# A change to a kernel

A Trainium2 kernel in raw Bass. Each change is traced through the code before it is run; then its result is given, and at the end why.

## The inputs

The reference program's inputs, by name, type and shape:

~~~text
x: float32 [16, 128, 128]
fside_BxSxS_0: float32 [16, 128, 128]
itok_B_0_5: int32 [16]
itok_B_0_2: int32 [16]
itok_B_0_7: int32 [16]
L0_cond_braak_embed: float32 [6, 128]
L0_attn_Wq: float32 [128, 128]
L0_attn_Wk: float32 [128, 128]
L0_attn_Wv: float32 [128, 128]
L0_attn_Wo: float32 [128, 128]
L0_cond2_Wi0: float32 [5, 128, 512]
L0_cond2_Wi1: float32 [5, 128, 512]
L0_cond2_Wo: float32 [5, 512, 128]
L0_cond2_sWi0: float32 [128, 512]
L0_cond2_sWi1: float32 [128, 512]
L0_cond2_sWo: float32 [512, 128]
L0_cond2_g0: float32 [256, 128]
L0_cond2_g1: float32 [128, 2]
L0_ffn_Wg: float32 [128, 8]
L0_ffn_bg: float32 [8]
L0_ffn_We: float32 [8, 128, 128]
L0_ffn_be: float32 [8, 128]
L1_cond_W1: float32 [128, 32]
L1_cond_b1: float32 [32]
L1_cond_v: float32 [32]
L1_attn_Wq: float32 [128, 128]
L1_attn_Wk: float32 [128, 128]
L1_attn_Wv: float32 [128, 256]
L1_attn_Wg: float32 [128, 256]
L1_attn_Wo: float32 [256, 128]
L1_attn_gn_weight: float32 [64]
L1_cond2_weight: float32 [8, 128, 128]
L1_cond2_bias: float32 [8, 128]
L1_ffn_w1: float32 [512, 128]
L1_ffn_b1: float32 [512]
L1_ffn_w2: float32 [128, 512]
L1_ffn_b2: float32 [128]
~~~

## The kernel

This version passes the check below. Parts that the changes do not touch are left out, as marked.

~~~python
from contextlib import ExitStack
import concourse.bass as bass
from concourse import mybir
F32 = mybir.dt.float32
BF16 = mybir.dt.bfloat16
F16 = mybir.dt.float16
FP8 = mybir.dt.float8e4
I32 = mybir.dt.int32
ALU = mybir.AluOpType
ACT = mybir.ActivationFunctionType
AX = mybir.AxisListType.X
P = 128
B = 16
NEG = -1.0e30
H0, DH0 = 16, 8
HQ = 4
QUARTERS = H0 // HQ
E0, FF = 5, 512
FC = FF // P
NE = 8
A1 = 32
H1, DV1 = 4, 64
VD = H1 * DV1
def ge(eng, sem, count):
    if isinstance(count, int) and count <= 0:
        return
    eng.wait_ge(sem, count)
def apart(eng, passed):
    eng.sem_inc(passed, 1)
def row(t):
    return slice(t, t + 1) if isinstance(t, int) else bass.ds(t, 1)
def steps(eng, lag, step):
    head = (lag + 3) // 2 * 2
    for t in range(head):
        step(t, t % 2, t // 2)
    with eng.Fori(head // 2, B // 2) as k:
        step(2 * k, 0, k)
        step(2 * k + 1, 1, k)
    for t in range(B, B + lag):
        step(t, t % 2, t // 2)
def live(t, lag):
    return not isinstance(t, int) or 0 <= t - lag < B
def layer0_attention(nc, D, on, after):
    sb, sem, bank, xx, ident, idx = on.sb, on.sem, on.bank, on.xx, on.ident, on.idx
    eb = sb("eb", [P, B, P])
    kt = sb("kt", [P, B, P])
    vs = sb("vs", [P, 2, P])
    wqk = sb("wqk", [P, 4, P])
    wv = sb("wv", [P, P])
    wo = sb("wo", [P, P])
    rope0 = sb("rope0", [P, 4, P])
    own = sb("own", [P, HQ])
    identb = sb("identb", [P, P], BF16)
    causal = sb("causal", [P, HQ, P], BF16)
    causalf = sb("causalf", [P, P])
    a_bf = sem("a_bf")
    qts = sb("qts", [P, 2, P])
    nmc = sb("nmc", [P, 2])
    pc = sb("pc", [P, 2, P])
    sumc = sb("sumc", [P, 2])
    rc = sb("rc", [P, 2])
    pn = sb("pn", [P, 2, P])
    pts = sb("pts", [P, 2, P])
    yts = sb("yts", [P, 2, P])
    rtmp = sb("rtmp", [P, 4, P])
    qkr = sb("qkr", [P, 2, 2, P])
    kbd = sb("kbd", [P, 2, HQ, P])
    va = sb("va", [P, 2, H0, DH0 + 1])
    nmh = sb("nmh", [P, 2, HQ])
    ph = sb("ph", [P, 2, HQ, P])
    pth = sb("pth", [P, 2, HQ, P])
    rh = sb("rh", [P, H0])
    ao = sb("ao", [P, P])
    aot = sb("aot", [P, P])
    s_idx, s_ident, s_x, s_xt = sem("s_idx"), sem("s_ident"), sem("s_x"), sem("s_xt")
    s_eb, s_kt, s_wqk, s_wvo, s_rope0, s_small0 = (sem(n) for n in (
        "s_eb", "s_kt", "s_wqk", "s_wvo", "s_rope0", "s_small0"))
    (a_ones, a_qt, a_s, a_max, a_exp, a_rec, a_pn, a_ptp, a_pt, a_ytp, a_yt, a_qk, a_vp, a_v, a_rt, a_rope, a_kbd,
     a_hs, a_hm, a_he, a_ht, a_hev_d, a_hev_a, a_pv, a_rh, a_ao, a_atp, a_aot, a_ow, a_x) = (sem(n) for n in (
         "a_ones", "a_qt", "a_s", "a_max", "a_exp", "a_rec", "a_pn", "a_ptp", "a_pt", "a_ytp", "a_yt", "a_qk", "a_vp",
         "a_v", "a_rt", "a_rope", "a_kbd", "a_hs", "a_hm", "a_he", "a_ht", "a_hev_d", "a_hev_a", "a_pv", "a_rh", "a_ao",
         "a_atp", "a_aot", "a_ow", "a_x"))
    s_vs = [sem("s_vs0"), sem("s_vs1")]
    block = nc.Block()
    with block:
        @block.sync
        def _(sp):
            sp.dma_start(idx[:, :, :], D["idx"]).then_inc(s_idx, 16)
            sp.dma_start(xx[:, 1], D["xt"]).then_inc(s_xt, 16)
            sp.dma_start(kt[:, :, :], D["kt"]).then_inc(s_kt, 16)
            sp.wait_ge(s_idx, 16)
            with sp.Fori(0, B) as b:
                stage = sp.value_load(idx[0:1, 0, bass.ds(b, 1)], min_val=0, max_val=5)
                sp.dma_start(eb[:, bass.ds(b, 1), :].rearrange("p o s -> p (o s)"),
                             D["braak"][bass.ds(stage, 1), :].to_broadcast([P, P])).then_inc(s_eb, 16)
            sp.dma_start(ident[:, :], D["ident"]).then_inc(s_ident, 16)
            sp.dma_start(wqk[:, :, :], D["wqk"]).then_inc(s_wqk, 16)
            sp.dma_start(wv[:, :], D["wv"]).then_inc(s_wvo, 16)
            sp.dma_start(wo[:, :], D["wo"]).then_inc(s_wvo, 16)
            sp.dma_start(rope0[:, :, :], D["rope0"]).then_inc(s_rope0, 16)
            sp.dma_start(own[:, :], D["own"]).then_inc(s_small0, 16)
            sp.dma_start(causalf[:, :], D["causal"]).then_inc(s_small0, 16)
            sp.dma_start(xx[:, 0], D["x"]).then_inc(s_x, 16)
            def step(t, p, k):
                ge(sp, a_ytp, t - 1)
                sp.dma_start(vs[:, p, :], D["v"][row(t)].rearrange("o t d -> (o t) d")).then_inc(s_vs[p], 16)
            steps(sp, 0, step)
            after(sp)
        @block.gpsimd
        def _(pool):
            pool.memset(va[:, :, :, DH0:DH0 + 1], 1.0).then_inc(a_ones, 1)
            pool.wait_ge(s_small0, 32)
            def step(t, p, k):
                ge(pool, a_rope, t + 1)
                ge(pool, a_hs, 4 * (t - 1))
                apart(pool, on.passed_pool)
                for j in range(HQ):
                    ins = pool.tensor_scalar(kbd[:, p, j, :], qkr[:, p, 1, :], own[:, j:j + 1], 1.0, ALU.mult, ALU.mult)
                ins.then_inc(a_kbd, 1)
            steps(pool, 0, step)
        @block.tensor
        def _(pe):
            pe.wait_ge(s_kt, 16)
            pe.wait_ge(s_ident, 16)
            pe.wait_ge(s_wqk, 16)
            pe.wait_ge(s_wvo, 32)
            pe.wait_ge(a_bf, 2)
            pe.wait_ge(a_ones, 1)
            def scores(h, ph_, g):
                n = 4 * h + g
                b = bank[3 + g % 2]
                ge(pe, a_he, n - 1)
                if g == 0:
                    ge(pe, a_kbd, h + 1)
                pe.matmul(b, qkr[32 * g:32 * g + 32, ph_, 0, :], kbd[32 * g:32 * g + 32, ph_, :, :],
                          start=True, stop=False)
                pe.matmul(b, identb[:, :], causal[:, :, :], start=False, stop=True).then_inc(a_hs, 1)
            def turn(h, g):
                n = 4 * h + g
                b = bank[5 + g % 2]
                ge(pe, a_he, n + 1)
                ge(pe, a_hev_d if g % 2 == 0 else a_hev_a, 2 * h + g // 2)
                for j in range(HQ):
                    ins = pe.transpose(b[:, j * P:(j + 1) * P], ph[:, g % 2, j, :], ident[:, :])
                ins.then_inc(a_ht, 1)
            def weigh(h, ph_, g):
                ge(pe, a_hev_d if g % 2 == 0 else a_hev_a, 2 * h + g // 2 + 1)
                if g == 0:
                    ge(pe, a_v, h + 1)
                    ge(pe, a_x, h)
                for j in range(HQ):
                    k = HQ * g + j
                    ins = pe.matmul(bank[7][:, k * 9:k * 9 + 9], pth[:, g % 2, j, :], va[:, ph_, k, :],
                                    start=True, stop=True)
                ins.then_inc(a_pv, 1)
            def step(t, p, k):
                c, h, o = t, t - 1, t - 2
                q = 1 - p
                if live(t, 1):
                    scores(h, q, 0)
                if live(t, 0):
                    ge(pe, a_qt, c + 1)
                    ge(pe, a_yt, c)
                    pe.matmul(bank[0][:, 0:P], qts[:, p, :], kt[:, row(c), :], start=True, stop=True).then_inc(a_s, 1)
                if live(t, 1):
                    scores(h, q, 1)
                if live(t, 2):
                    ge(pe, a_ao, o + 1)
                    pe.transpose(bank[7][:, 0:P], ao[:, :], ident[:, :]).then_inc(a_atp, 1)
                if live(t, 1):
                    turn(h, 0)
                if live(t, 2):
                    ge(pe, a_aot, o + 1)
                    pe.matmul(bank[7][:, 0:P], aot[:, :], wo[:, :], start=True, stop=True)
                    pe.matmul(bank[7][:, P:2 * P], wo[:, :], aot[:, :], start=True, stop=True).then_inc(a_ow, 1)
                if live(t, 0):
                    ge(pe, a_pn, c + 1)
                    pe.transpose(bank[0][:, 0:P], pn[:, p, :], ident[:, :]).then_inc(a_ptp, 1)
                if live(t, 1):
                    scores(h, q, 2)
                if live(t, 0):
                    ge(pe, a_pt, c + 1)
                    ge(pe, s_vs[p], 16 * (k + 1))
                    pe.matmul(bank[0][:, 0:P], vs[:, p, :], pts[:, p, :], start=True, stop=True).then_inc(a_ytp, 1)
                if live(t, 1):
                    turn(h, 1)
                    weigh(h, q, 0)
                    scores(h, q, 3)
                if live(t, 0):
                    ge(pe, a_yt, c + 1)
                    ge(pe, a_rt, c)
                    for j in range(4):
                        ins = pe.matmul(bank[2][:, j * P:(j + 1) * P], wqk[:, j, :], yts[:, p, :], start=True, stop=True)
                    ins.then_inc(a_qk, 1)
                    ge(pe, a_v, c)
                    pe.matmul(bank[1][:, 0:P], yts[:, p, :], wv[:, :], start=True, stop=True).then_inc(a_vp, 1)
                if live(t, 1):
                    turn(h, 2)
                    weigh(h, q, 1)
                    turn(h, 3)
                    weigh(h, q, 2)
                    weigh(h, q, 3)
            steps(pe, 2, step)
        @block.scalar
        def _(act):
            def exps(h, g):
                ge(act, a_hm, 4 * h + g + 1)
                ge(act, a_ht, 4 * h + g - 1)
                for j in range(HQ):
                    ins = act.activation(ph[:, g % 2, j, :], bank[3 + g % 2][:, j * P:(j + 1) * P], ACT.Exp,
                                         bias=nmh[:, g % 2, j:j + 1])
                ins.then_inc(a_he, 1)
            def turned(h, g):
                ge(act, a_ht, 4 * h + g + 1)
                ge(act, a_pv, 4 * h + g - 1)
                act.activation(pth[:, g % 2, :, :], bank[5 + g % 2], ACT.Copy).then_inc(a_hev_a, 1)
            act.preload_act_table(ACT.Exp)
            def step(t, p, k):
                c, h, o = t, t - 1, t - 2
                if live(t, 1):
                    exps(h, 0)
                if live(t, 0):
                    ge(act, a_max, c + 1)
                    ge(act, a_pn, c - 1)
                    act.activation(pc[:, p, :], bank[0][:, 0:P], ACT.Exp, bias=nmc[:, p:p + 1],
                                   accum_out=sumc[:, p:p + 1]).then_inc(a_exp, 1)
                if live(t, 2):
                    ge(act, a_atp, o + 1)
                    ge(act, a_ow, o)
                    act.activation(aot[:, :], bank[7][:, 0:P], ACT.Copy).then_inc(a_aot, 1)
                if live(t, 1):
                    exps(h, 1)
                if live(t, 0):
                    ge(act, a_ptp, c + 1)
                    ge(act, a_ytp, c - 1)
                    act.activation(pts[:, p, :], bank[0][:, 0:P], ACT.Copy).then_inc(a_pt, 1)
                if live(t, 1):
                    exps(h, 2)
                if live(t, 0):
                    ge(act, a_ytp, c + 1)
                    ge(act, a_vp, c - 1)
                    act.activation(yts[:, p, :], bank[0][:, 0:P], ACT.Copy).then_inc(a_yt, 1)
                if live(t, 1):
                    turned(h, 1)
                    exps(h, 3)
                if live(t, 0):
                    ge(act, a_vp, c + 1)
                    ge(act, a_pv, 4 * (c - 1))
                    act.activation(va[:, p, :, 0:DH0], bank[1][:, 0:P].rearrange("p (h d) -> p h d", h=H0),
                                   ACT.Copy).then_inc(a_v, 1)
                if live(t, 1):
                    turned(h, 3)
            steps(act, 2, step)
        @block.vector
        def _(dve):
            dve.wait_ge(s_ident, 16)
            dve.tensor_copy(identb[:, :], ident[:, :]).then_inc(a_bf, 1)
            dve.wait_ge(s_small0, 32)
            dve.tensor_copy(causal[:, :, :], causalf[:, :].unsqueeze(1).to_broadcast([P, HQ, P])).then_inc(a_bf, 1)
            dve.wait_ge(s_xt, 16)
            dve.wait_ge(s_eb, 16 * B)
            dve.wait_ge(s_rope0, 16)
            dve.wait_ge(s_x, 16)
            def maxima(h, g):
                ge(dve, a_hs, 4 * h + g + 1)
                ge(dve, a_he, 4 * h + g - 1)
                dve.tensor_reduce(nmh[:, g % 2, :], bank[3 + g % 2].rearrange("p (h k) -> p h k", h=HQ), AX, ALU.max,
                                  negate=True).then_inc(a_hm, 1)
            def turned(h, g):
                ge(dve, a_ht, 4 * h + g + 1)
                ge(dve, a_pv, 4 * h + g - 1)
                dve.tensor_copy(pth[:, g % 2, :, :], bank[5 + g % 2]).then_inc(a_hev_d, 1)
            def step(t, p, k):
                c, h, o = t, t - 1, t - 2
                if live(t, 0):
                    ge(dve, a_s, c - 1)
                    dve.tensor_tensor(qts[:, p, :], xx[:, 1, row(c), :], eb[:, row(c), :], ALU.add).then_inc(a_qt, 1)
                if live(t, 1):
                    maxima(h, 0)
                if live(t, 2):
                    ge(dve, a_pv, 4 * (o + 1))
                    ge(dve, a_atp, o)
                    av = bank[7][:, 0:H0 * 9].rearrange("p (h e) -> p h e", h=H0)
                    dve.reciprocal(rh[:, :], av[:, :, DH0:DH0 + 1]).then_inc(a_rh, 1)
                    ge(dve, a_rh, o + 1)
                    dve.tensor_tensor(ao[:, :].rearrange("p (h d) -> p h d", h=H0), av[:, :, 0:DH0],
                                      rh[:, :].unsqueeze(2).to_broadcast([P, H0, DH0]), ALU.mult).then_inc(a_ao, 1)
                if live(t, 0):
                    ge(dve, a_s, c + 1)
                    ge(dve, a_exp, c - 1)
                    dve.tensor_reduce(nmc[:, p:p + 1], bank[0][:, 0:P], AX, ALU.max, negate=True).then_inc(a_max, 1)
                if live(t, 1):
                    maxima(h, 1)
                if live(t, 0):
                    ge(dve, a_exp, c + 1)
                    dve.reciprocal(rc[:, p:p + 1], sumc[:, p:p + 1]).then_inc(a_rec, 1)
                    ge(dve, a_rec, c + 1)
                    ge(dve, a_ptp, c - 1)
                    dve.tensor_scalar(pn[:, p, :], pc[:, p, :], rc[:, p:p + 1], None, ALU.mult).then_inc(a_pn, 1)
                if live(t, 1):
                    turned(h, 0)
                if live(t, 2):
                    ge(dve, a_ow, o + 1)
                    both = xx[:, :, row(o), :]
                    dve.tensor_tensor(both, bank[7][:, 0:2 * P].rearrange("p (a n) -> p a n", a=2), both,
                                      ALU.add).then_inc(a_x, 1)
                if live(t, 1):
                    maxima(h, 2)
                    maxima(h, 3)
                if live(t, 0):
                    ge(dve, a_qk, c + 1)
                    ge(dve, a_rope, c)
                    dve.tensor_tensor(rtmp[:, :, :], bank[2].rearrange("p (j s) -> p j s", j=4), rope0[:, :, :],
                                      ALU.mult).then_inc(a_rt, 1)
                    ge(dve, a_rt, c + 1)
                    ge(dve, a_hs, 4 * (c - 1))
                    ge(dve, a_kbd, c - 1)
                    dve.tensor_tensor(qkr[:, p, :, :], rtmp[:, 0:4:2, :], rtmp[:, 1:4:2, :], ALU.add).then_inc(a_rope, 1)
                if live(t, 1):
                    turned(h, 2)
            steps(dve, 2, step)
def layer0_gated_ffn(nc, D, on):
    sb, sem, bank, xx, idx, load = on.sb, on.sem, on.bank, on.xx, on.idx, on.load
    ewi = sb("ewi", [P, 2, 2, FF])
# ... lines 325 to 344 left out
    with nc.Block() as block:
        @block.sync
        def _(sp):
            def step(t, p, k):
                ge(sp, b_dn[0], t - 1)
                e = sp.value_load(idx[0:1, 1, row(t)], min_val=0, max_val=E0 - 1)
                sp.dma_start(ewi[:, p, 0, :], D["ewi0"][bass.ds(e, 1)].rearrange("o d f -> (o d) f")).then_inc(s_ew[p], 16)
                sp.dma_start(ewi[:, p, 1, :], D["ewi1"][bass.ds(e, 1)].rearrange("o d f -> (o d) f")).then_inc(s_ew[p], 16)
                sp.dma_start(ewo[:, p, :, :], D["ewo"][bass.ds(e, 1)].rearrange("o p c d -> (o p) c d")).then_inc(s_ew[p], 16)
            steps(sp, 0, step)
        @block.tensor
        def _(pe):
# ... lines 357 to 370 left out
            def step(t, p, k):
                if live(t, 0):
                    up(t, 1, load["swi"])
                if live(t, 1):
                    ge(pe, b_est, t - 2)
                    down(t - 1, 1 - p, 0, ewo[:, 1 - p])
                if live(t, 0):
                    ge(pe, s_ew[p], 48 * (k + 1))
                    up(t, 0, ewi[:, p])
                if live(t, 1):
                    down(t - 1, 1 - p, 1, load["swo"])
            steps(pe, 1, step)
            pe.wait_ge(b_est, B)
            pe.matmul(bank[6][:, 0:B], load["g0"][:, 0, :], est[:, 0, :, 0], start=True, stop=False)
            pe.matmul(bank[6][:, 0:B], load["g0"][:, 1, :], est[:, 1, :, 0], start=False, stop=True).then_inc(b_g, 1)
            pe.wait_ge(b_relu, 1)
            pe.matmul(bank[7][:, 0:B], load["g1"][:, 0, :], hgate[:, :], start=True, stop=True)
            pe.matmul(bank[7][:, B:2 * B], load["g1"][:, 1, :], hgate[:, :], start=True, stop=True).then_inc(b_l, 1)
        @block.scalar
        def _(act):
            act.preload_act_table(ACT.Gelu_apprx_tanh)
            def step(t, p, k):
                for w, lag in ((1, 0), (0, 0)):
                    if live(t, lag):
                        ge(act, b_up[w], t + 1)
                        ge(act, b_hid[w], t)
                        act.activation(gel[:, w, :], bank[2 * w], ACT.Gelu_apprx_tanh).then_inc(b_gel[w], 1)
                    if w == 1 and live(t, 2):
                        o = t - 2
                        ge(act, b_dn[0], o + 1)
                        ge(act, b_dn[1], o + 1)
                        act.activation(est[:, :, row(o), :], bank[4 + p][:, 0:2 * P].rearrange("p (w s) -> p w s", w=2),
                                       ACT.Copy).then_inc(b_est, 1)
            steps(act, 2, step)
            act.preload_act_table(ACT.Exp)
            act.wait_ge(b_d, 1)
            act.activation(eg[:, :, :], dg[:, :, :], ACT.Exp).then_inc(b_e, 1)
            act.wait_ge(b_w, 1)
            for b in range(B):
                act.activation(est1[:, b, :], est[:, 1, b, :], ACT.Copy, scale=wg[:, 1, b:b + 1]).then_inc(b_sh, 1)
        @block.vector
        def _(dve):
            def step(t, p, k):
                for w in (1, 0):
                    ge(dve, b_gel[w], t + 1)
                    ge(dve, b_dn[w], t - 1)
                    dve.tensor_tensor(hid[:, p, w, :], gel[:, w, :], bank[2 * w + 1], ALU.mult).then_inc(b_hid[w], 1)
            steps(dve, 0, step)
            dve.wait_ge(b_g, 1)
            dve.tensor_scalar(hgate[:, :], bank[6][:, 0:B], 0.0, None, ALU.max).then_inc(b_relu, 1)
            dve.wait_ge(b_l, 1)
            dve.tensor_copy(lg[:, :, :], bank[7][:, 0:2 * B].rearrange("p (w b) -> p w b", w=2)).then_inc(b_lc, 1)
            dve.wait_ge(b_lc, 1)
            dve.tensor_tensor(mg[:, :], lg[:, 0, :], lg[:, 1, :], ALU.max).then_inc(b_m, 1)
            dve.wait_ge(b_m, 1)
            dve.tensor_tensor(dg[:, :, :], lg[:, :, :], mg[:, :].unsqueeze(1).to_broadcast([P, 2, B]),
# ... lines 427 to 429 left out
            dve.wait_ge(b_s, 1)
            dve.reciprocal(rg[:, :], sg[:, :]).then_inc(b_r, 1)
            dve.wait_ge(b_r, 1)
            dve.tensor_tensor(wg[:, :, :], eg[:, :, :], rg[:, :].unsqueeze(1).to_broadcast([P, 2, B]),
                              ALU.mult).then_inc(b_w, 1)
            dve.wait_ge(b_w, 1)
            for b in range(B):
                dve.wait_ge(b_sh, b + 1)
                dve.scalar_tensor_tensor(on.c2t[:, b, :], est[:, 0, b, :], wg[:, 0, b:b + 1], est1[:, b, :],
                                         ALU.mult, ALU.add).then_inc(b_c, 1)
    on.b_c = b_c
def layer0_mixture(nc, D, on):
    sb, sem, bank, xx, ident, load = on.sb, on.sem, on.bank, on.xx, on.ident, on.load
    L = sb("L", [P, B, NE])
# ... lines 444 to 479 left out
    with nc.Block() as block:
        @block.gpsimd
        def _(pool):
            def step(t, p, k):
                if live(t, 0):
                    ge(pool, c_y, t - 1)
                    pool.tensor_copy(c2s[:, p, :], on.c2t[:, row(t), :].rearrange("p o s -> p (o s)")).then_inc(c_c2, 1)
                if live(t, 2):
                    ge(pool, c_xs, t - 1)
                    pool.tensor_copy(xx[:, 0, row(t - 2), :].rearrange("p o s -> p (o s)"), xs[:, p, :]).then_inc(c_xx, 1)
            steps(pool, 2, step)
        @block.tensor
# ... lines 492 to 498 left out
            def step(t, p, k):
                if live(t, 0):
                    ge(pe, c_c2, t + 1)
                    ge(pe, c_lo, t - 1)
                    ge(pe, c_hi, t - 1)
                    for j in range(2):
                        b = bank[2 * p + j]
                        pe.matmul(b, ones3[:, :], beb[:, j * 512:(j + 1) * 512], start=True, stop=False)
                        ins = pe.matmul(b, c2s[:, p, :], load["we"][:, j * 512:(j + 1) * 512], start=False, stop=True)
                    ins.then_inc(c_y, 1)
                if live(t, 2):
                    o = t - 2
                    ge(pe, c_xs, o + 1)
                    ge(pe, c_xt, o - 1)
                    pe.transpose(bank[4 + p][:, 0:P], xs[:, p, :], ident[:, :]).then_inc(c_xp, 1)
            steps(pe, 2, step)
        @block.scalar
        def _(act):
            act.wait_ge(c_r, 1)
            act.activation(e2[:, :], dd[:, :], ACT.Exp).then_inc(c_e, 1)
            act.wait_ge(c_g, 1)
            def step(t, p, k):
                if live(t, 0):
                    ge(act, c_y, t + 1)
                    ge(act, c_ys, t - 1)
                    for e in range(4):
                        ins = act.activation(yw[:, p, e, :], bank[2 * p][:, e * P:(e + 1) * P], ACT.Copy,
                                             scale=gs[:, row(t), e:e + 1].rearrange("p o e -> p (o e)"))
                    ins.then_inc(c_lo, 1)
                if live(t, 2):
                    o = t - 2
                    ge(act, c_xp, o + 1)
                    act.activation(xx[:, 1, row(o), :], bank[4 + p][:, 0:P], ACT.Copy).then_inc(c_xt, 1)
            steps(act, 2, step)
# ... lines 533 to 618 left out
    sb, sem, bank, xx, ident, load = on.sb, on.sem, on.bank, on.xx, on.ident, on.load
# ... lines 620 to 634 left out
        def _(pool):
            def step(t, p, k):
                ge(pool, d_zp, t - 1)
                pool.tensor_copy(xd[:, p, :], xx[:, 0, row(t), :].rearrange("p o s -> p (o s)")).then_inc(d_xd, 1)
            steps(pool, 0, step)
# ... lines 640 to 706 left out
    sb, sem, bank, xx, ident, load, zt = on.sb, on.sem, on.bank, on.xx, on.ident, on.load, on.zt
# ... lines 708 to 863 left out
def layer1_quantized_ffn(nc, D, on, out):
    sb, sem, bank, xx, idx, load = on.sb, on.sem, on.bank, on.xx, on.idx, on.load
# ... lines 866 to 876 left out
    with nc.Block() as block:
        @block.sync
        def _(sp):
            def step(t, p, k):
                if live(t, 0):
                    ge(sp, f_y, t - 1)
                    e = sp.value_load(idx[0:1, 2, row(t)], min_val=0, max_val=7)
                    sp.dma_start(wsub[:, p, :], D["wsub"][bass.ds(e, 1)].rearrange("o h d -> (o h) d")).then_inc(s_ws[p], 16)
                if live(t, 2):
                    ge(sp, f_fin, t - 1)
                    sp.dma_start(out[row(t - 2)].rearrange("o s d -> (o s) d"), fin[:, p, :]).then_inc(s_out[p], 16)
            steps(sp, 2, step)
            sp.wait_ge(s_out[0], 16 * (B // 2))
            sp.wait_ge(s_out[1], 16 * (B // 2))
# ... lines 891 to 934 left out
        def _(dve):
            load.wait(dve, "quantized")
            dve.tensor_copy(wq8[:, :, :], load["w2f"][:, :, :], saturate=False).then_inc(f_q, 1)
            dve.tensor_copy(bq[:, :], load["b2f"][:, :]).then_inc(f_q, 1)
            dve.wait_ge(f_q, 2)
            def step(t, p, k):
                ge(dve, f_o, t - 1)
                ge(dve, f_fin, t - 3)
                dve.tensor_tensor(o16[:, p, :], bank[4 + p][:, 0:P], bq[:, :], ALU.add).then_inc(f_o16, 1)
                ge(dve, f_o16, t - 1)
                ge(dve, s_out[p], 16 * (k - 1))
                dve.tensor_tensor(fin[:, p, :], o16[:, p, :], xx[:, 0, row(t - 2), :].rearrange("p o s -> p (o s)"),
                                  ALU.add).then_inc(f_fin, 1)
            def lagged(t, p, k):
                if live(t, 2):
                    step(t, p, k)
            steps(dve, 2, lagged)
class Loads:
    def __init__(self, sb, sem, D):
        self.sb, self.sem, self.D, self.groups, self.sems, self.tensors = sb, sem, D, {}, {}, {}
    def add(self, group, name, shape, dt=F32):
# ... lines 956 to 959 left out
    def __getitem__(self, name):
        return self.tensors[name]
    def start(self, eng, group):
        for name in self.groups[group]:
            eng.dma_start(self.tensors[name][:], self.D[name]).then_inc(self.sems[group], 16)
    def wait(self, eng, group):
        eng.wait_ge(self.sems[group], 16 * len(self.groups[group]))
class Chip:
    pass
def build(nc, D, out, last_phase=5):
    with ExitStack() as ctx:
        on = Chip()
        on.sb = lambda name, shape, dt=F32: ctx.enter_context(nc.sbuf_tensor(name, shape, dt))
        on.sem = lambda name: ctx.enter_context(nc.semaphore(name))
        ps = ctx.enter_context(nc.psum_tensor("ps", [P, 8, 512], F32))
        on.bank = [ps[:, i, :] for i in range(8)]
        on.xx = on.sb("xx", [P, 2, B, P])
        on.ident = on.sb("ident", [P, P])
        on.idx = on.sb("idx", [1, 3, B], I32)
        on.mk = on.sb("mk", [P, B, P + 1])
        on.s_mk = on.sem("s_mk")
        on.passed_pool, on.passed_pe, on.passed_act = (on.sem(n) for n in ("passed_pool", "passed_pe", "passed_act"))
        on.c2t = on.sb("c2t", [P, B, P])
        on.zt = on.sb("zt", [P, B, P])
# ... lines 984 to 1008 left out
        load.add("quantized", "b2f", [P, P])
        def later_loads(sp):
            for group in load.groups:
                load.start(sp, group)
            with sp.Fori(0, B) as b:
                kind = sp.value_load(on.idx[0:1, 1, bass.ds(b, 1)], min_val=0, max_val=E0 - 1)
                sp.dma_start(on.mk[:, bass.ds(b, 1), :].rearrange("p o s -> p (o s)"),
                             D["masks"][bass.ds(kind, 1)].rearrange("o j l -> (o j) l")).then_inc(on.s_mk, 16)
        def phase(part, *more):
            with ExitStack() as scratch:
                on.sb = lambda name, shape, dt=F32: scratch.enter_context(nc.sbuf_tensor(name, shape, dt))
# ... lines 1020 to 1036 left out
                def _(sp):
                    for g in load.groups:
                        load.wait(sp, g)
                    sp.wait_ge(on.s_mk, 16 * B)
                    sp.dma_start(out.rearrange("b s d -> s b d"), src[:, :, :]).then_inc(s_dbg, 16)
                    sp.wait_ge(s_dbg, 16)
# ... lines 1043 to 1052 left out
    rope0 = np.stack([cos * scale, sin * scale, cos, sin], 1).astype(f)
    own = ((np.arange(P)[:, None] // DH0) % HQ == np.arange(HQ)[None]).astype(f)
    causal = np.where(np.arange(P)[None] > np.arange(P)[:, None], NEG, 0.0)
    causal = causal.astype(f)
# ... lines 1057 to 1076 left out
def layouts(i):
# ... lines 1078 to 1101 left out
    return {
        **late, "idx": np.stack([i["itok_B_0_5"], i["itok_B_0_2"], i["itok_B_0_7"]])[None],
        "x": np.transpose(i["x"], (1, 0, 2)), "xt": np.transpose(i["x"], (2, 0, 1)),
        "kt": np.transpose(i["fside_BxSxS_0"], (2, 0, 1)), "v": i["fside_BxSxS_0"],
        "braak": i["L0_cond_braak_embed"],
        "wqk": np.stack([wq, wq[:, swap], wk, wk[:, swap]], 1),
        "wv": np.transpose(i["L0_attn_Wv"]), "wo": np.transpose(i["L0_attn_Wo"]),
    }
def kernel(**inputs):
# ... lines 1111 to 1114 left out
    arrays, D = {}, {}
    for name, a in {**layouts({k: np.asarray(v) for k, v in inputs.items()}), **constants()}.items():
        a = np.ascontiguousarray(a)
        arrays[f"in_{name}"] = a
        D[name] = nc.dram_tensor(f"in_{name}", a.shape, mybir.dt.from_np(a.dtype), kind="ExternalInput").ap()
    out = nc.dram_tensor("out_0_dram", (B, P, P), F32, kind="ExternalOutput").ap()
# ... lines 1121 to 1123 left out
~~~

## The check

Each version is built for the chip and then run in the instruction-level simulator with its race detector on. The run must end, and the outputs must be finite and agree with the reference within bounds. A version can fail by a data race, a semaphore race, a deadlock, NaN or inf, wrong values, a read of memory that it has not written, or a refusal by the build. The simulator fills memory that was never written with NaN and refuses most reads of bytes that still belong to an earlier tile.

## Change 1, to the kernel above

~~~diff
--- before.py
+++ after.py
@@ -29,20 +29,21 @@
     eng.sem_inc(passed, 1)
 def row(t):
     return slice(t, t + 1) if isinstance(t, int) else bass.ds(t, 1)
-def steps(eng, lag, step):
+def steps(eng, lag, step, ahead=0):
     head = (lag + 3) // 2 * 2
+    last = (B - ahead) // 2 * 2
     for t in range(head):
         step(t, t % 2, t // 2)
-    with eng.Fori(head // 2, B // 2) as k:
+    with eng.Fori(head // 2, last // 2) as k:
         step(2 * k, 0, k)
         step(2 * k + 1, 1, k)
-    for t in range(B, B + lag):
+    for t in range(last, B + lag):
         step(t, t % 2, t // 2)
 def live(t, lag):
     return not isinstance(t, int) or 0 <= t - lag < B
-def layer0_attention(nc, D, on, after):
+def layer0_attention(nc, D, on, later_loads):
     sb, sem, bank, xx, ident, idx = on.sb, on.sem, on.bank, on.xx, on.ident, on.idx
-    eb = sb("eb", [P, B, P])
+    emb = sb("emb", [P, 6, P])
     kt = sb("kt", [P, B, P])
     vs = sb("vs", [P, 2, P])
     wqk = sb("wqk", [P, 4, P])
@@ -51,9 +52,8 @@
     rope0 = sb("rope0", [P, 4, P])
     own = sb("own", [P, HQ])
     identb = sb("identb", [P, P], BF16)
+    causalf = sb("causalf", [P, P])
     causal = sb("causal", [P, HQ, P], BF16)
-    causalf = sb("causalf", [P, P])
-    a_bf = sem("a_bf")
     qts = sb("qts", [P, 2, P])
     nmc = sb("nmc", [P, 2])
     pc = sb("pc", [P, 2, P])
@@ -65,74 +65,83 @@
     rtmp = sb("rtmp", [P, 4, P])
     qkr = sb("qkr", [P, 2, 2, P])
     kbd = sb("kbd", [P, 2, HQ, P])
-    va = sb("va", [P, 2, H0, DH0 + 1])
+    vz = sb("vz", [P, 2, H0, 32])
     nmh = sb("nmh", [P, 2, HQ])
     ph = sb("ph", [P, 2, HQ, P])
     pth = sb("pth", [P, 2, HQ, P])
-    rh = sb("rh", [P, H0])
-    ao = sb("ao", [P, P])
+    sumh = sb("sumh", [P, 2, H0])
+    rh = sb("rh", [P, H0, DH0])
+    rhs_ = sb("rhs", [P, H0])
+    rbt = sb("rbt", [P, P])
     aot = sb("aot", [P, P])
-    s_idx, s_ident, s_x, s_xt = sem("s_idx"), sem("s_ident"), sem("s_x"), sem("s_xt")
-    s_eb, s_kt, s_wqk, s_wvo, s_rope0, s_small0 = (sem(n) for n in (
-        "s_eb", "s_kt", "s_wqk", "s_wvo", "s_rope0", "s_small0"))
-    (a_ones, a_qt, a_s, a_max, a_exp, a_rec, a_pn, a_ptp, a_pt, a_ytp, a_yt, a_qk, a_vp, a_v, a_rt, a_rope, a_kbd,
-     a_hs, a_hm, a_he, a_ht, a_hev_d, a_hev_a, a_pv, a_rh, a_ao, a_atp, a_aot, a_ow, a_x) = (sem(n) for n in (
-         "a_ones", "a_qt", "a_s", "a_max", "a_exp", "a_rec", "a_pn", "a_ptp", "a_pt", "a_ytp", "a_yt", "a_qk", "a_vp",
-         "a_v", "a_rt", "a_rope", "a_kbd", "a_hs", "a_hm", "a_he", "a_ht", "a_hev_d", "a_hev_a", "a_pv", "a_rh", "a_ao",
-         "a_atp", "a_aot", "a_ow", "a_x"))
+    s_idx, s_ident, s_x, s_emb, s_wqk, s_wvo, s_rope0, s_small0 = (sem(n) for n in (
+        "s_idx", "s_ident", "s_x", "s_emb", "s_wqk", "s_wvo", "s_rope0", "s_small0"))
+    s_in = [sem("s_in_first"), sem("s_in_rest")]
     s_vs = [sem("s_vs0"), sem("s_vs1")]
-    block = nc.Block()
-    with block:
+    (a_bf, a_zero, a_qt, a_s, a_max, a_exp, a_rec, a_pn, a_ptp, a_pt, a_ytp, a_yt, a_qk, a_vp, a_v, a_rt, a_rope, a_kbd,
+     a_hs, a_hm, a_he, a_ht, a_hev_d, a_hev_a, a_pv, a_rs, a_rh, a_rbp, a_rb, a_aot, a_ow, a_x) = (sem(n) for n in (
+         "a_bf", "a_zero", "a_qt", "a_s", "a_max", "a_exp", "a_rec", "a_pn", "a_ptp", "a_pt", "a_ytp", "a_yt", "a_qk",
+         "a_vp", "a_v", "a_rt", "a_rope", "a_kbd", "a_hs", "a_hm", "a_he", "a_ht", "a_hev_d", "a_hev_a", "a_pv", "a_rs",
+         "a_rh", "a_rbp", "a_rb", "a_aot", "a_ow", "a_x"))
+    FIRST = 4
+    with nc.Block() as block:
         @block.sync
         def _(sp):
             sp.dma_start(idx[:, :, :], D["idx"]).then_inc(s_idx, 16)
-            sp.dma_start(xx[:, 1], D["xt"]).then_inc(s_xt, 16)
-            sp.dma_start(kt[:, :, :], D["kt"]).then_inc(s_kt, 16)
-            sp.wait_ge(s_idx, 16)
-            with sp.Fori(0, B) as b:
-                stage = sp.value_load(idx[0:1, 0, bass.ds(b, 1)], min_val=0, max_val=5)
-                sp.dma_start(eb[:, bass.ds(b, 1), :].rearrange("p o s -> p (o s)"),
-                             D["braak"][bass.ds(stage, 1), :].to_broadcast([P, P])).then_inc(s_eb, 16)
-            sp.dma_start(ident[:, :], D["ident"]).then_inc(s_ident, 16)
-            sp.dma_start(wqk[:, :, :], D["wqk"]).then_inc(s_wqk, 16)
-            sp.dma_start(wv[:, :], D["wv"]).then_inc(s_wvo, 16)
-            sp.dma_start(wo[:, :], D["wo"]).then_inc(s_wvo, 16)
-            sp.dma_start(rope0[:, :, :], D["rope0"]).then_inc(s_rope0, 16)
-            sp.dma_start(own[:, :], D["own"]).then_inc(s_small0, 16)
-            sp.dma_start(causalf[:, :], D["causal"]).then_inc(s_small0, 16)
-            sp.dma_start(xx[:, 0], D["x"]).then_inc(s_x, 16)
+            sp.dma_start(emb[:, :, :], D["emb"]).then_inc(s_emb, 16)
+            sp.dma_start(xx[:, 1, 0:FIRST], D["xt"][:, 0:FIRST]).then_inc(s_in[0], 16)
+            sp.dma_start(kt[:, 0:FIRST], D["kt"][:, 0:FIRST]).then_inc(s_in[0], 16)
             def step(t, p, k):
                 ge(sp, a_ytp, t - 1)
                 sp.dma_start(vs[:, p, :], D["v"][row(t)].rearrange("o t d -> (o t) d")).then_inc(s_vs[p], 16)
+                if isinstance(t, int) and t == 1:
+                    sp.dma_start(xx[:, 1, FIRST:B], D["xt"][:, FIRST:B]).then_inc(s_in[1], 16)
+                    sp.dma_start(kt[:, FIRST:B], D["kt"][:, FIRST:B]).then_inc(s_in[1], 16)
+                    sp.dma_start(xx[:, 0], D["x"]).then_inc(s_x, 16)
+                    sp.wait_ge(s_idx, 16)
+                    later_loads(sp)
             steps(sp, 0, step)
-            after(sp)
         @block.gpsimd
         def _(pool):
-            pool.memset(va[:, :, :, DH0:DH0 + 1], 1.0).then_inc(a_ones, 1)
+            pool.memset(vz[:, :, :, :], 0.0).then_inc(a_zero, 1)
+            pool.wait_ge(s_idx, 16)
+            pool.wait_ge(s_emb, 16)
             pool.wait_ge(s_small0, 32)
-            def step(t, p, k):
-                ge(pool, a_rope, t + 1)
-                ge(pool, a_hs, 4 * (t - 1))
-                apart(pool, on.passed_pool)
-                for j in range(HQ):
-                    ins = pool.tensor_scalar(kbd[:, p, j, :], qkr[:, p, 1, :], own[:, j:j + 1], 1.0, ALU.mult, ALU.mult)
-                ins.then_inc(a_kbd, 1)
-            steps(pool, 0, step)
+            pool.wait_ge(s_in[0], 32)
+            def step(t, p, k):
+                if t == 3 if isinstance(t, int) else False:
+                    pool.wait_ge(s_in[1], 32)
+                if live(t, -1):
+                    c, q = t + 1, 1 - p
+                    stage = pool.value_load(idx[0:1, 0, row(c)], min_val=0, max_val=5)
+                    ge(pool, a_s, c - 1)
+                    apart(pool, on.passed_pool)
+                    pool.tensor_tensor(qts[:, q, :], xx[:, 1, row(c), :].rearrange("p o s -> p (o s)"),
+                                       emb[:, bass.ds(stage, 1), :].rearrange("p o s -> p (o s)"),
+                                       ALU.add).then_inc(a_qt, 1)
+                if live(t, 0):
+                    ge(pool, a_rope, t + 1)
+                    ge(pool, a_hs, 4 * (t - 1))
+                    apart(pool, on.passed_pool)
+                    for j in range(HQ):
+                        ins = pool.tensor_scalar(kbd[:, p, j, :], qkr[:, p, 1, :], own[:, j:j + 1], 1.0, ALU.mult, ALU.mult)
+                    ins.then_inc(a_kbd, 1)
+            step(-1, 1, -1)
+            steps(pool, 0, step, ahead=1)
         @block.tensor
         def _(pe):
-            pe.wait_ge(s_kt, 16)
+            pe.wait_ge(s_in[0], 32)
             pe.wait_ge(s_ident, 16)
             pe.wait_ge(s_wqk, 16)
             pe.wait_ge(s_wvo, 32)
             pe.wait_ge(a_bf, 2)
-            pe.wait_ge(a_ones, 1)
-            def scores(h, ph_, g):
+            def scores(h, q, g):
                 n = 4 * h + g
                 b = bank[3 + g % 2]
                 ge(pe, a_he, n - 1)
                 if g == 0:
                     ge(pe, a_kbd, h + 1)
-                pe.matmul(b, qkr[32 * g:32 * g + 32, ph_, 0, :], kbd[32 * g:32 * g + 32, ph_, :, :],
+                pe.matmul(b, qkr[32 * g:32 * g + 32, q, 0, :], kbd[32 * g:32 * g + 32, q, :, :],
                           start=True, stop=False)
                 pe.matmul(b, identb[:, :], causal[:, :, :], start=False, stop=True).then_inc(a_hs, 1)
             def turn(h, g):
@@ -143,72 +152,84 @@
                 for j in range(HQ):
                     ins = pe.transpose(b[:, j * P:(j + 1) * P], ph[:, g % 2, j, :], ident[:, :])
                 ins.then_inc(a_ht, 1)
-            def weigh(h, ph_, g):
+            def weigh(h, q, g):
                 ge(pe, a_hev_d if g % 2 == 0 else a_hev_a, 2 * h + g // 2 + 1)
                 if g == 0:
                     ge(pe, a_v, h + 1)
-                    ge(pe, a_x, h)
+                    ge(pe, a_aot, h)
                 for j in range(HQ):
-                    k = HQ * g + j
-                    ins = pe.matmul(bank[7][:, k * 9:k * 9 + 9], pth[:, g % 2, j, :], va[:, ph_, k, :],
-                                    start=True, stop=True)
+                    ins = pe.matmul(bank[7][32 * g:32 * g + 32, 0:P], vz[:, q, HQ * g + j, :], pth[:, g % 2, j, :],
+                                    start=(j == 0), stop=(j == HQ - 1), tile_position=(0, 32 * g))
                 ins.then_inc(a_pv, 1)
             def step(t, p, k):
                 c, h, o = t, t - 1, t - 2
                 q = 1 - p
+                if isinstance(t, int) and t == 3:
+                    pe.wait_ge(s_in[1], 32)
                 if live(t, 1):
                     scores(h, q, 0)
-                if live(t, 0):
-                    ge(pe, a_qt, c + 1)
-                    ge(pe, a_yt, c)
-                    pe.matmul(bank[0][:, 0:P], qts[:, p, :], kt[:, row(c), :], start=True, stop=True).then_inc(a_s, 1)
-                if live(t, 1):
-                    scores(h, q, 1)
-                if live(t, 2):
-                    ge(pe, a_ao, o + 1)
-                    pe.transpose(bank[7][:, 0:P], ao[:, :], ident[:, :]).then_inc(a_atp, 1)
-                if live(t, 1):
-                    turn(h, 0)
-                if live(t, 2):
-                    ge(pe, a_aot, o + 1)
-                    pe.matmul(bank[7][:, 0:P], aot[:, :], wo[:, :], start=True, stop=True)
-                    pe.matmul(bank[7][:, P:2 * P], wo[:, :], aot[:, :], start=True, stop=True).then_inc(a_ow, 1)
-                if live(t, 0):
-                    ge(pe, a_pn, c + 1)
-                    pe.transpose(bank[0][:, 0:P], pn[:, p, :], ident[:, :]).then_inc(a_ptp, 1)
-                if live(t, 1):
-                    scores(h, q, 2)
+                if live(t, 2):
+                    turn(o, 3)
+                    ge(pe, a_rh, o + 1)
+                    ge(pe, a_x, o)
+                    pe.transpose(bank[1][:, 0:P], rh[:, :, :].rearrange("p h d -> p (h d)"), ident[:, :]).then_inc(a_rbp, 1)
+                    weigh(o, p, 2)
                 if live(t, 0):
                     ge(pe, a_pt, c + 1)
                     ge(pe, s_vs[p], 16 * (k + 1))
                     pe.matmul(bank[0][:, 0:P], vs[:, p, :], pts[:, p, :], start=True, stop=True).then_inc(a_ytp, 1)
                 if live(t, 1):
-                    turn(h, 1)
-                    weigh(h, q, 0)
-                    scores(h, q, 3)
+                    scores(h, q, 1)
+                    turn(h, 0)
+                if live(t, 2):
+                    weigh(o, p, 3)
                 if live(t, 0):
                     ge(pe, a_yt, c + 1)
                     ge(pe, a_rt, c)
                     for j in range(4):
                         ins = pe.matmul(bank[2][:, j * P:(j + 1) * P], wqk[:, j, :], yts[:, p, :], start=True, stop=True)
                     ins.then_inc(a_qk, 1)
-                    ge(pe, a_v, c)
-                    pe.matmul(bank[1][:, 0:P], yts[:, p, :], wv[:, :], start=True, stop=True).then_inc(a_vp, 1)
+                    pe.matmul(bank[0][:, 0:P], yts[:, p, :], wv[:, :], start=True, stop=True).then_inc(a_vp, 1)
+                if live(t, 1):
+                    scores(h, q, 2)
+                    turn(h, 1)
+                    weigh(h, q, 0)
+                if live(t, -1):
+                    ge(pe, a_qt, c + 2)
+                    ge(pe, a_v, c + 1)
+                    pe.matmul(bank[0][:, 0:P], qts[:, q, :], kt[:, row(c + 1), :], start=True, stop=True).then_inc(a_s, 1)
+                if live(t, 1):
+                    scores(h, q, 3)
+                if live(t, 2):
+                    ge(pe, a_aot, o + 1)
+                    pe.matmul(bank[1][:, 0:P], aot[:, :], wo[:, :], start=True, stop=True)
+                    pe.matmul(bank[1][:, P:2 * P], wo[:, :], aot[:, :], start=True, stop=True).then_inc(a_ow, 1)
                 if live(t, 1):
                     turn(h, 2)
                     weigh(h, q, 1)
-                    turn(h, 3)
-                    weigh(h, q, 2)
-                    weigh(h, q, 3)
-            steps(pe, 2, step)
+                if live(t, -1):
+                    ge(pe, a_pn, c + 2)
+                    pe.transpose(bank[0][:, 0:P], pn[:, q, :], ident[:, :]).then_inc(a_ptp, 1)
+            step(-1, 1, -1)
+            steps(pe, 2, step, ahead=1)
         @block.scalar
         def _(act):
-            def exps(h, g):
+            act.dma_start(ident[:, :], D["ident"]).then_inc(s_ident, 16)
+            act.dma_start(wqk[:, :, :], D["wqk"]).then_inc(s_wqk, 16)
+            act.dma_start(wv[:, :], D["wv"]).then_inc(s_wvo, 16)
+            act.dma_start(wo[:, :], D["wo"]).then_inc(s_wvo, 16)
+            act.dma_start(causalf[:, :], D["causal"]).then_inc(s_small0, 16)
+            act.dma_start(own[:, :], D["own"]).then_inc(s_small0, 16)
+            act.dma_start(rope0[:, :, :], D["rope0"]).then_inc(s_rope0, 16)
+            act.wait_ge(a_zero, 1)
+            def exps(h, q, g):
                 ge(act, a_hm, 4 * h + g + 1)
                 ge(act, a_ht, 4 * h + g - 1)
+                if g == 0:
+                    ge(act, a_rs, h - 1)
                 for j in range(HQ):
                     ins = act.activation(ph[:, g % 2, j, :], bank[3 + g % 2][:, j * P:(j + 1) * P], ACT.Exp,
-                                         bias=nmh[:, g % 2, j:j + 1])
+                                         bias=nmh[:, g % 2, j:j + 1], accum_out=sumh[:, q, HQ * g + j:HQ * g + j + 1])
                 ins.then_inc(a_he, 1)
             def turned(h, g):
                 ge(act, a_ht, 4 * h + g + 1)
@@ -217,50 +238,52 @@
             act.preload_act_table(ACT.Exp)
             def step(t, p, k):
                 c, h, o = t, t - 1, t - 2
-                if live(t, 1):
-                    exps(h, 0)
-                if live(t, 0):
-                    ge(act, a_max, c + 1)
-                    ge(act, a_pn, c - 1)
-                    act.activation(pc[:, p, :], bank[0][:, 0:P], ACT.Exp, bias=nmc[:, p:p + 1],
-                                   accum_out=sumc[:, p:p + 1]).then_inc(a_exp, 1)
-                if live(t, 2):
-                    ge(act, a_atp, o + 1)
-                    ge(act, a_ow, o)
-                    act.activation(aot[:, :], bank[7][:, 0:P], ACT.Copy).then_inc(a_aot, 1)
-                if live(t, 1):
-                    exps(h, 1)
-                if live(t, 0):
-                    ge(act, a_ptp, c + 1)
-                    ge(act, a_ytp, c - 1)
-                    act.activation(pts[:, p, :], bank[0][:, 0:P], ACT.Copy).then_inc(a_pt, 1)
-                if live(t, 1):
-                    exps(h, 2)
+                q = 1 - p
+                if live(t, 2):
+                    turned(o, 3)
+                if live(t, 1):
+                    exps(h, q, 0)
                 if live(t, 0):
                     ge(act, a_ytp, c + 1)
                     ge(act, a_vp, c - 1)
                     act.activation(yts[:, p, :], bank[0][:, 0:P], ACT.Copy).then_inc(a_yt, 1)
-                if live(t, 1):
-                    turned(h, 1)
-                    exps(h, 3)
+                if live(t, 2):
+                    ge(act, a_rbp, o + 1)
+                    ge(act, a_aot, o)
+                    act.activation(rbt[:, :], bank[1][:, 0:P], ACT.Copy).then_inc(a_rb, 1)
+                if live(t, 1):
+                    exps(h, q, 1)
                 if live(t, 0):
                     ge(act, a_vp, c + 1)
                     ge(act, a_pv, 4 * (c - 1))
-                    act.activation(va[:, p, :, 0:DH0], bank[1][:, 0:P].rearrange("p (h d) -> p h d", h=H0),
-                                   ACT.Copy).then_inc(a_v, 1)
-                if live(t, 1):
-                    turned(h, 3)
-            steps(act, 2, step)
+                    for j in range(HQ):
+                        ins = act.activation(vz[:, p, j:H0:HQ, DH0 * j:DH0 * (j + 1)],
+                                             bank[0][:, 0:P].rearrange("p (g j d) -> p g j d", g=4, j=HQ)[:, :, j, :],
+                                             ACT.Copy)
+                    ins.then_inc(a_v, 1)
+                if live(t, 1):
+                    turned(h, 1)
+                    exps(h, q, 2)
+                if live(t, -1):
+                    ge(act, a_max, c + 2)
+                    ge(act, a_pn, c)
+                    act.activation(pc[:, q, :], bank[0][:, 0:P], ACT.Exp, bias=nmc[:, q:q + 1],
+                                   accum_out=sumc[:, q:q + 1]).then_inc(a_exp, 1)
+                if live(t, 1):
+                    exps(h, q, 3)
+                if live(t, -1):
+                    ge(act, a_ptp, c + 2)
+                    ge(act, a_ytp, c)
+                    act.activation(pts[:, q, :], bank[0][:, 0:P], ACT.Copy).then_inc(a_pt, 1)
+            step(-1, 1, -1)
+            steps(act, 2, step, ahead=1)
         @block.vector
         def _(dve):
             dve.wait_ge(s_ident, 16)
             dve.tensor_copy(identb[:, :], ident[:, :]).then_inc(a_bf, 1)
             dve.wait_ge(s_small0, 32)
             dve.tensor_copy(causal[:, :, :], causalf[:, :].unsqueeze(1).to_broadcast([P, HQ, P])).then_inc(a_bf, 1)
-            dve.wait_ge(s_xt, 16)
-            dve.wait_ge(s_eb, 16 * B)
             dve.wait_ge(s_rope0, 16)
-            dve.wait_ge(s_x, 16)
             def maxima(h, g):
                 ge(dve, a_hs, 4 * h + g + 1)
                 ge(dve, a_he, 4 * h + g - 1)
@@ -272,41 +295,22 @@
                 dve.tensor_copy(pth[:, g % 2, :, :], bank[5 + g % 2]).then_inc(a_hev_d, 1)
             def step(t, p, k):
                 c, h, o = t, t - 1, t - 2
-                if live(t, 0):
-                    ge(dve, a_s, c - 1)
-                    dve.tensor_tensor(qts[:, p, :], xx[:, 1, row(c), :], eb[:, row(c), :], ALU.add).then_inc(a_qt, 1)
+                q = 1 - p
+                if live(t, 2):
+                    ge(dve, a_he, 4 * (o + 1))
+                    dve.reciprocal(rhs_[:, :], sumh[:, p, :]).then_inc(a_rs, 1)
+                    ge(dve, a_rs, o + 1)
+                    ge(dve, a_rbp, o)
+                    dve.tensor_copy(rh[:, :, :], rhs_[:, :].unsqueeze(2).to_broadcast([P, H0, DH0])).then_inc(a_rh, 1)
                 if live(t, 1):
                     maxima(h, 0)
+                    maxima(h, 1)
+                    turned(h, 0)
                 if live(t, 2):
                     ge(dve, a_pv, 4 * (o + 1))
-                    ge(dve, a_atp, o)
-                    av = bank[7][:, 0:H0 * 9].rearrange("p (h e) -> p h e", h=H0)
-                    dve.reciprocal(rh[:, :], av[:, :, DH0:DH0 + 1]).then_inc(a_rh, 1)
-                    ge(dve, a_rh, o + 1)
-                    dve.tensor_tensor(ao[:, :].rearrange("p (h d) -> p h d", h=H0), av[:, :, 0:DH0],
-                                      rh[:, :].unsqueeze(2).to_broadcast([P, H0, DH0]), ALU.mult).then_inc(a_ao, 1)
-                if live(t, 0):
-                    ge(dve, a_s, c + 1)
-                    ge(dve, a_exp, c - 1)
-                    dve.tensor_reduce(nmc[:, p:p + 1], bank[0][:, 0:P], AX, ALU.max, negate=True).then_inc(a_max, 1)
-                if live(t, 1):
-                    maxima(h, 1)
-                if live(t, 0):
-                    ge(dve, a_exp, c + 1)
-                    dve.reciprocal(rc[:, p:p + 1], sumc[:, p:p + 1]).then_inc(a_rec, 1)
-                    ge(dve, a_rec, c + 1)
-                    ge(dve, a_ptp, c - 1)
-                    dve.tensor_scalar(pn[:, p, :], pc[:, p, :], rc[:, p:p + 1], None, ALU.mult).then_inc(a_pn, 1)
-                if live(t, 1):
-                    turned(h, 0)
-                if live(t, 2):
-                    ge(dve, a_ow, o + 1)
-                    both = xx[:, :, row(o), :]
-                    dve.tensor_tensor(both, bank[7][:, 0:2 * P].rearrange("p (a n) -> p a n", a=2), both,
-                                      ALU.add).then_inc(a_x, 1)
-                if live(t, 1):
-                    maxima(h, 2)
-                    maxima(h, 3)
+                    ge(dve, a_rb, o + 1)
+                    ge(dve, a_ow, o)
+                    dve.tensor_tensor(aot[:, :], bank[7][:, 0:P], rbt[:, :], ALU.mult).then_inc(a_aot, 1)
                 if live(t, 0):
                     ge(dve, a_qk, c + 1)
                     ge(dve, a_rope, c)
@@ -317,8 +321,30 @@
                     ge(dve, a_kbd, c - 1)
                     dve.tensor_tensor(qkr[:, p, :, :], rtmp[:, 0:4:2, :], rtmp[:, 1:4:2, :], ALU.add).then_inc(a_rope, 1)
                 if live(t, 1):
+                    maxima(h, 2)
+                if live(t, -1):
+                    ge(dve, a_s, c + 2)
+                    ge(dve, a_exp, c)
+                    dve.tensor_reduce(nmc[:, q:q + 1], bank[0][:, 0:P], AX, ALU.max, negate=True).then_inc(a_max, 1)
+                if live(t, 1):
+                    maxima(h, 3)
+                if live(t, -1):
+                    ge(dve, a_exp, c + 2)
+                    dve.reciprocal(rc[:, q:q + 1], sumc[:, q:q + 1]).then_inc(a_rec, 1)
+                    ge(dve, a_rec, c + 2)
+                    ge(dve, a_ptp, c)
+                    dve.tensor_scalar(pn[:, q, :], pc[:, q, :], rc[:, q:q + 1], None, ALU.mult).then_inc(a_pn, 1)
+                if live(t, 1):
                     turned(h, 2)
-            steps(dve, 2, step)
+                if live(t, 2):
+                    if isinstance(t, int) and t == 2:
+                        dve.wait_ge(s_x, 16)
+                    ge(dve, a_ow, o + 1)
+                    both = xx[:, :, row(o), :]
+                    dve.tensor_tensor(both, bank[1][:, 0:2 * P].rearrange("p (a n) -> p a n", a=2), both,
+                                      ALU.add).then_inc(a_x, 1)
+            step(-1, 1, -1)
+            steps(dve, 2, step, ahead=1)
 def layer0_gated_ffn(nc, D, on):
     sb, sem, bank, xx, idx, load = on.sb, on.sem, on.bank, on.xx, on.idx, on.load
     ewi = sb("ewi", [P, 2, 2, FF])
@@ -1103,7 +1129,7 @@
         **late, "idx": np.stack([i["itok_B_0_5"], i["itok_B_0_2"], i["itok_B_0_7"]])[None],
         "x": np.transpose(i["x"], (1, 0, 2)), "xt": np.transpose(i["x"], (2, 0, 1)),
         "kt": np.transpose(i["fside_BxSxS_0"], (2, 0, 1)), "v": i["fside_BxSxS_0"],
-        "braak": i["L0_cond_braak_embed"],
+        "emb": np.broadcast_to(i["L0_cond_braak_embed"], (P, 6, P)),
         "wqk": np.stack([wq, wq[:, swap], wk, wk[:, swap]], 1),
         "wv": np.transpose(i["L0_attn_Wv"]), "wo": np.transpose(i["L0_attn_Wo"]),
     }
~~~

### Trace

1. Hunks in order.
- `steps` gains `ahead`: the loop ends at `last = (B - ahead) // 2 * 2` and the tail starts there.
- `eb` becomes `emb` [P,6,P]; `causalf` moves; `a_bf` joins the tuple.
- `va` becomes zero-padded `vz`; `sumh`, `rh`, `rhs_`, `rbt` replace the ones column and `ao`. `s_in[0]`, `s_in[1]` replace `s_xt`, `s_kt`.
- sync: `xt` and `kt` split at FIRST=4, the second part issued in step 1 with `x` and `later_loads`.
- gpsimd: now makes `qts` for batch t+1, then `kbd`.
- tensor: `weigh` writes bank 7 by quadrant; bank 1 takes the transpose of `rh` and the output product; `wv` goes to bank 0; scores run one batch ahead.
- scalar: weight loads, `accum_out=sumh`, four copies into `vz`, reordered steps.
- vector: reciprocal of `sumh`, product `aot`, reordered steps.
- `layouts`: `emb` replaces `braak`.

2. Trip counts. With ahead=0, `last`=16, so other callers are unchanged. With lag 2, ahead 1: head=(5)//2*2=4, last=15//2*2=14. Static steps are 0..3, loop k=2..6 covers 4..13, tail 14..17. With lag 0, ahead 1 on the Pool queue: head=3//2*2=2, static 0 and 1, loop k=1..6 covers 2..13, tail 14, 15. `step(-1, 1, -1)` gives c=0, q=0. At t=15, `live(15,-1)` asks 16<16, false, so 16 scores are made. Counts close.

3. Layouts and engines. `emb` is [128,6,128], matching its load. `vz[:, p, j:H0:HQ, 8j:8j+8]` is [P,4,8], as is the rearranged bank 0 slice. `weigh`: stationary `vz` is [128,32], output partitions 32g..32g+31 and `tile_position=(0, 32*g)` agree with the column-tile rule. The Pool operands are all SBUF. No refusal shows.

4. Does `start=(j == 0)` in bank 7 disturb another group? The Trainium skill's PSUM page puts the clearing at bank × written quadrant. Group g uses only quadrant g, and its four matmuls are consecutive. Head HQ*g+j fills columns 8j..8j+7 and zeros elsewhere, so the sum packs four heads in 32 partitions. `rh` transposed has row 8*head+d, the same order. Closed by `vz[:, q, HQ * g + j, :]`.

5. Bank 0 over batch c: score, read by max and exp; `ge(pe, a_pn, c + 2)` before the transpose; `a_pt` before the v product; `a_yt` before the `wv` product; `ge(pe, a_v, c + 1)` before the next score. Each write follows the last reader.

6. Bank 1 over o: `ge(pe, a_x, o)` before the `rh` transpose; `a_rb` is waited by the `aot` product, and `ge(pe, a_aot, o + 1)` guards the `wo` products. Bank 7: `ge(pe, a_aot, h)` precedes group 0 of h, after the read for h-1. Closed.

7. Could the new order deadlock? Take t=5: c=5, h=4, o=3. PE `turn(3,3)` needs a_he 16, from ACT step 4. `a_rh` 4 needs the same a_he and a_rbp 3. `weigh(3,2)` needs a_hev_d 8, from DVE step 4. ACT `turned(3,3)` needs a_ht 16 and a_pv 14, the latter from PE step 4. DVE `turned(4,0)` needs a_pv 15, given by `weigh(3,2)`, and a_ht 17, reached before PE waits in `weigh(3,3)`. PE `a_yt` 6 comes after ACT `exps(4,0)`, already enabled. DVE's rope needs a_qk 6 and a_kbd 5; Pool reaches kbd 4 with a_s 4. The score for 6 needs a_qt 7 and a_v 6, then DVE and ACT handle it after `maxima(4,2)` and `exps(4,2)`, both enabled. No cycle.

8. Scratch reuse. `exps` at g=0 waits `a_rs` for h-1, so the same parity of `sumh` has been read. `rbt` waits `a_aot` for o, `rh` waits `a_rbp` for o. `vz` is zeroed under `a_zero`, which ACT awaits; its reuse waits a_pv 4(c-1). Closed.

9. Who guards batches 4..15 of the new split input? PE: `if isinstance(t, int) and t == 3: pe.wait_ge(s_in[1], 32)`. Its step 3 is static (head=4), and the score for c=4 follows in that step, so `kt` is covered. Pool has `if t == 3 if isinstance(t, int) else False: pool.wait_ge(s_in[1], 32)`. Its head is 2. Integer values of t there are -1, 0, 1, 14, 15; t=3 arrives as `2 * k + 1` with a loop variable. The condition is therefore false on every traced call, and the wait is never emitted.

10. Is the missing wait supplied by another chain? At loop trip k=1, p=1, Pool makes c=4: it waits `a_s` ≥ 3 and then reads `xx[:, 1, row(c), :]`, row 4, written by `sp.dma_start(xx[:, 1, FIRST:B], ...)`. a_s=3 is the score of batch 2, issued in PE step 1. Pool's previous waits are a_rope 3 and a_hs 4 (step 2). a_rope 3 follows PE's qk in step 2; a_hs 4 is batch 0's scores in step 1. PE's wait on `s_in[1]` comes only at step 3. DVE and ACT never wait on it. Pool's initial `wait_ge(s_in[0], 32)` covers rows 0..3 only.

11. Does SP's issue order help? The row 4.. transfer is issued in SP step 1, and later V transfers use other semaphores. The Trainium skill's DMA page says DMAs through one queue are not ordered in completion; only the full completion count shows landed data. So V arrivals prove nothing here. The read of row 4 by Pool is unordered with the DMA write.

12. Batch 5 for comparison: before it Pool passes a_rope ≥ 4, whose batch 3 projection is issued in PE step 3 after PE's wait. From there a transitive order exists. One batch, c=4, remains exposed on every build.

13. Other moved reads: DVE waits `s_x` at static t=2 before its first update; updating xx half 1 row 0 is after a_s chains. SP waits `s_idx` before `later_loads`. No further fault shows. The lines of `build` that pass `later_loads`, and parts of `layouts`, are left out.

14. Weighing: the transfer is issued early and will probably land before Pool reaches batch 4, so values may well be right; but a race detector has no edge between that DMA write and the Pool read. The forecast is a data race on `xx[:, 1, 4]`, ahead of any numerical failure or unwritten read.

Verdict before the run: it fails with a data race (chance of passing: 4 in 100).

### Result

The version passed the check.

## Why change 1 passed

A near version failed with a data race:

~~~text
RaceCondition: Single-core race (core 0)
READ(idx) without proper synchronization with prior op WRITE(idx) that updates s_idx to 16, but this READ only waited on s_idx >= 0. The prior op is SDMA packets on HWDGE queue of SP (qSPDynamicHW) engines 0 (#0 on engine 0).
Prior Instruction I-52 :  SP DMACopy out=[dt.int32@idx_set:[[48, 1], [1, 48]]] in=[dt.int32@in_idx_set:[[48, 1], [1, 48]]] queue=qSPDynamicHW mode=Copy oob_is_err=True cce_op=AluOpType.bypass single_packet=False ant_dge_precooked=True  update:S[s_idx]+=16
Current Instruction I-98 :  SP TensorLoad out=[R[SP_tmp_load_idx_91]] in=[dt.int32@idx_set:R[SP_tmp_96][[48, 1], [1, 1]], dt.int32@idx_set:R[SP_tpb_base_hi][[48, 1], [1, 1]]] 
~~~

From that version to this one:

~~~diff
--- before.py
+++ after.py
@@ -99,4 +99,5 @@
                     sp.dma_start(kt[:, FIRST:B], D["kt"][:, FIRST:B]).then_inc(s_in[1], 16)
                     sp.dma_start(xx[:, 0], D["x"]).then_inc(s_x, 16)
+                    sp.wait_ge(s_idx, 16)
                     later_loads(sp)
             steps(sp, 0, step)
~~~

The near version's run shows the break closest to this change. The old SP code ran `sp.wait_ge(s_idx, 16)` before its embedding loop; the near version drops that loop and wait and puts no wait in their place. Its SP then reaches `later_loads(sp)` in static step 1, having waited on nothing: `ge(sp, a_ytp, t - 1)` emits no wait for t=0 or 1. `later_loads` executes `sp.value_load(on.idx[0:1, 1, bass.ds(b, 1)], ...)`. The message names I-52, the `idx` DMA, and I-98, an SP TensorLoad, waited only to 0; that load is likely this one. The restored `sp.wait_ge(s_idx, 16)` orders them. Issuing the DMA from SP does not complete it. Pool's own wait cannot help SP.

Batch 4 of `xt` is also ordered, though Pool's `s_in[1]` wait is never emitted. SP queues `xx[:, 1, FIRST:B]` in step 1 and V of batch 2 in step 2. PE waits `ge(pe, s_vs[p], 16 * (k + 1))`, 32, then a_ytp 3, a_yt 3, a_qk 3 and a_rope 3 lead to Pool's step 2, before it reads row 4 in step 3. The DMA page's rule: each engine's semaphore increment lands after all its earlier writes. Both transfers span 128 partitions, so 16 engines each. That the detector credits this chain is likely; the pass does not name it.

On a chip. No chip run of this version is shown, and a pass in the simulator leaves that open.

The trace in hindsight. Step 11 went wrong: "So V arrivals prove nothing here." It took the warning that later data may land first and dropped the same page's rule on the semaphore increment, a strongly ordered write behind every earlier write of its engine. The page's exception is a later transfer on fewer engines; `vs[:, p, :]` and `xx[:, 1, FIRST:B]` both have 128 partitions. Step 10 followed a_rope 3 back to the projection but stopped before `ge(pe, s_vs[p], 16 * (k + 1))`, which is 32 at t=2. Step 12 therefore wrongly calls batch 4 exposed, and step 14 wrongly says that no edge joins the DMA write to Pool's read. Step 9 is right that Pool's wait vanishes.

Step 7 miscounts: DVE's rope for c=5 waits `ge(dve, a_kbd, c - 1)`, 4, not 5; Pool reaches that count in its step 3, where its a_s wait is 3 (a_s 4 belongs to the kbd of batch 4, which this rope does not need). Step 13 names SP's `s_idx` wait in one clause, without noting that the old wait went with the removed loop or that nothing else orders the read.

To carry over. When a removed block carried a wait, find every later reader on that engine which relied on it. Before calling a DMA unguarded, check whether a later, fully awaited DMA on the same queue covers all the same SDMA engines, since its increments land after their earlier writes.
